# Rescheduling the hand-over from the conv steps to the first expert: transposes, statistics, weight splits and the hidden-layer high halves across PE, ACT and DVE

A Trainium2 kernel in raw Bass, reviewed for correctness before it was run.

## The reference

~~~python
import numpy as np
import jax
import jax.numpy as jnp
def _softmax(x, axis=-1):
    return jax.nn.softmax(x, axis=axis)
def _gelu(x):
    return jax.nn.gelu(x, approximate=True)
def _silu(x):
    return jax.nn.silu(x)
def _sigmoid(x):
    return jax.nn.sigmoid(x)
def _layernorm(x, axis=-1, eps=1e-05):
    m = jnp.mean(x, axis=axis, keepdims=True)
    v = jnp.var(x, axis=axis, keepdims=True)
    return (x - m) / jnp.sqrt(v + eps)
def _scatter_add(tgt, idx, src, axis=0):
    return tgt.at[idx].add(src)
def _segment_sum(src, seg, n):
    return jax.ops.segment_sum(src, seg, n)
kernel_name = 'mk_conv_preact_d4_conv_nchw8_r4_8d78a8'
def setup_inputs(seed: int=0):
    np.random.seed(seed)
    _w = jnp.asarray
    def _rec_inputs():
        import jax
        import jax.numpy as jnp
        _gk = jax.random.key(seed)
        x = -0.0001546 + 1 * jax.random.normal(jax.random.fold_in(_gk, 1), (4, 8, 256, 256), jnp.float32)
        return x
    x = _rec_inputs()
    def _L0_conv_setup():
        import jax, jax.numpy as jnp
        import numpy as np
        key = jax.random.key(seed)
        k1, k2, k3 = jax.random.split(key, 3)
        x = jax.random.normal(k1, (16, 8, 256, 256), dtype=jnp.float32)
        weight = jax.random.normal(k2, (8, 8, 3, 3), dtype=jnp.float32) * 0.1
        bias = jax.random.normal(k3, (8,), dtype=jnp.float32) * 0.1
        return {'x': x, 'weight': weight, 'bias': bias}
    _L0_conv_all = _L0_conv_setup()
    _L0_conv_in = {k: v for k, v in _L0_conv_all.items() if k in ('weight', 'bias')}
    del _L0_conv_all
    def _L1_conv_setup():
        import jax, jax.numpy as jnp
        import numpy as np
        key = jax.random.key(seed)
        k1, k2, k3 = jax.random.split(key, 3)
        x = jax.random.normal(k1, (16, 8, 256, 256), dtype=jnp.float32)
        weight = jax.random.normal(k2, (8, 8, 3, 3), dtype=jnp.float32) * 0.1
        bias = jax.random.normal(k3, (8,), dtype=jnp.float32) * 0.1
        return {'x': x, 'weight': weight, 'bias': bias}
    _L1_conv_all = _L1_conv_setup()
    _L1_conv_in = {k: v for k, v in _L1_conv_all.items() if k in ('weight', 'bias')}
    del _L1_conv_all
    def _L2_conv_setup():
        import jax, jax.numpy as jnp
        import numpy as np
        B, E, N, D, F = (2, 8, 256, 256, 1024)
        key = jax.random.key(seed)
        k_x, k_w1, k_w2 = jax.random.split(key, 3)
        x = jax.random.normal(k_x, (B, E, N, D), dtype=jnp.float32)
        w1 = jax.random.normal(k_w1, (E, D, F), dtype=jnp.float32) * (1.0 / np.sqrt(D))
        b1 = jnp.zeros((E, F), dtype=jnp.float32)
        w2 = jax.random.normal(k_w2, (E, F, D), dtype=jnp.float32) * (1.0 / np.sqrt(F))
        b2 = jnp.zeros((E, D), dtype=jnp.float32)
        return {'x': x, 'w1': w1, 'b1': b1, 'w2': w2, 'b2': b2}
    _L2_conv_all = _L2_conv_setup()
    _L2_conv_in = {k: v for k, v in _L2_conv_all.items() if k in ('w1', 'b1', 'w2', 'b2')}
    del _L2_conv_all
    def _L3_conv_setup():
        import jax, jax.numpy as jnp
        import numpy as np
        key = jax.random.key(seed)
        k1, k2, k3 = jax.random.split(key, 3)
        x = jax.random.normal(k1, (16, 8, 256, 256), dtype=jnp.float32)
        weight = jax.random.normal(k2, (8, 8, 3, 3), dtype=jnp.float32) * 0.1
        bias = jax.random.normal(k3, (8,), dtype=jnp.float32) * 0.1
        return {'x': x, 'weight': weight, 'bias': bias}
    _L3_conv_all = _L3_conv_setup()
    _L3_conv_in = {k: v for k, v in _L3_conv_all.items() if k in ('weight', 'bias')}
    del _L3_conv_all
    return {'x': x, 'L0_conv_weight': _L0_conv_in['weight'], 'L0_conv_bias': _L0_conv_in['bias'], 'L1_conv_weight': _L1_conv_in['weight'], 'L1_conv_bias': _L1_conv_in['bias'], 'L2_conv_w1': _L2_conv_in['w1'], 'L2_conv_b1': _L2_conv_in['b1'], 'L2_conv_w2': _L2_conv_in['w2'], 'L2_conv_b2': _L2_conv_in['b2'], 'L3_conv_weight': _L3_conv_in['weight'], 'L3_conv_bias': _L3_conv_in['bias']}
def reference(x, L0_conv_weight, L0_conv_bias, L1_conv_weight, L1_conv_bias, L2_conv_w1, L2_conv_b1, L2_conv_w2, L2_conv_b2, L3_conv_weight, L3_conv_bias):
    import jax
    import jax.numpy as jnp
    def _L0_conv_ref(x, weight, bias):
        import jax, jax.numpy as jnp
        import numpy as np
        out = jax.lax.conv_general_dilated(x, weight, window_strides=(1, 1), padding=((1, 1), (1, 1)), dimension_numbers=('NCHW', 'OIHW', 'NCHW'))
        return out + bias[None, :, None, None]
    def _L1_conv_ref(x, weight, bias):
        import jax, jax.numpy as jnp
        import numpy as np
        out = jax.lax.conv_general_dilated(x, weight, window_strides=(1, 1), padding=((1, 1), (1, 1)), dimension_numbers=('NCHW', 'OIHW', 'NCHW'))
        return out + bias[None, :, None, None]
    def _L2_conv_ref(x, w1, b1, w2, b2):
        import jax, jax.numpy as jnp
        import numpy as np
        B, E, N, D, F = (2, 8, 256, 256, 1024)
        h = jnp.einsum('bend,edf->benf', x, w1) + b1[None, :, None, :]
        h = jax.nn.gelu(h, approximate=False)
        out = jnp.einsum('benf,efd->bend', h, w2) + b2[None, :, None, :]
        return out
    def _L3_conv_ref(x, weight, bias):
        import jax, jax.numpy as jnp
        import numpy as np
        out = jax.lax.conv_general_dilated(x, weight, window_strides=(1, 1), padding=((1, 1), (1, 1)), dimension_numbers=('NCHW', 'OIHW', 'NCHW'))
        return out + bias[None, :, None, None]
    def _gn(v, G=4, eps=1e-05):
        B_, C_, H_, W_ = v.shape
        g = v.reshape(B_, G, C_ // G, H_, W_)
        m = jnp.mean(g, axis=(2, 3, 4), keepdims=True)
        s = jnp.var(g, axis=(2, 3, 4), keepdims=True)
        return ((g - m) / jnp.sqrt(s + eps)).reshape(v.shape)
    def _ln_c(v, eps=1e-06):
        m = jnp.mean(v, axis=1, keepdims=True)
        s = jnp.var(v, axis=1, keepdims=True)
        return (v - m) / jnp.sqrt(s + eps)
    def _ln_t(v, eps=1e-05):
        m = jnp.mean(v, axis=-1, keepdims=True)
        s = jnp.var(v, axis=-1, keepdims=True)
        return (v - m) / jnp.sqrt(s + eps)
    def _to_tokens(v):
        B_, C_, H_, W_ = v.shape
        return v.reshape(B_, C_, H_ * W_).transpose(0, 2, 1)
    def _from_tokens(t, like):
        B_, C_, H_, W_ = like.shape
        return t.transpose(0, 2, 1).reshape(B_, C_, H_, W_)
    x = x + _L0_conv_ref(_gn(x), L0_conv_weight, L0_conv_bias)
    x = x + _L1_conv_ref(_gn(x), L1_conv_weight, L1_conv_bias)
    x = x + _L2_conv_ref(_gn(x), L2_conv_w1, L2_conv_b1, L2_conv_w2, L2_conv_b2)
    x = x + _L3_conv_ref(_gn(x), L3_conv_weight, L3_conv_bias)
    return x
_drawn_inputs = setup_inputs
def setup_inputs(seed=0):
    import zlib
    import numpy as np
    out = dict(_drawn_inputs(seed))
    spreads = {'L2_conv_b1': (0.0, 0.284), 'L2_conv_b2': (0.0, 0.1)}
    factors = {}
    for name, (base, spread) in spreads.items():
        noise = np.random.default_rng([zlib.crc32(name.encode()), seed]).standard_normal(out[name].shape)
        drawn = base * np.exp(spread * noise) if base else spread * noise
        out[name] = jnp.asarray(drawn.astype(out[name].dtype))
    for name, factor in factors.items():
        out[name] = (out[name] * factor).astype(out[name].dtype)
    return out
~~~

## The kernel before

This version passed the check below.

Parts that the change does not touch are left out, as marked.

~~~python
from contextlib import ExitStack
import concourse.bass as bass
from concourse import mybir
ALU = mybir.AluOpType
ACT = mybir.ActivationFunctionType
F32 = mybir.dt.float32
F16 = mybir.dt.float16
U32 = mybir.dt.uint32
ds = bass.ds
P = 128
NB, NC, NH, NW = 4, 8, 256, 256
R = 8
W2 = 2
HALF_P = NC * R
NT = NH // R
NJ = NW // W2
IMG = NT * NJ
CH = 512
NCH = IMG // CH
TC = CH // NJ
NPR = NCH // 2
QUAD = 4
NQ = NCH // QUAD
PITCH = NJ + 2
GROUP = 2 * R * W2
EPS = 1e-5
NE, NF = 8, 1024
LAST = NE - 2
ENDING = ((LAST, 0, LAST), (LAST + 1, 0, LAST + 1), (LAST, 1, LAST + 2), (LAST + 1, 1, LAST + 3))
FT = NF // P
DH = W2
NPAIR = NB // 2
TT = 2 * NT
XS, WS, HS = 64.0, 256.0, 16.0
HK = 48
KH = HK + 1
ABOVE, BELOW, THIRD, DEAL = 0, 1, 2, 3
SIDE, EDGE, CWN = P, P + HALF_P, P + 2 * HALF_P
RING = 5
G_RING = 4
G2_BANK, TR_BANK, STAT_BANK = 4, 6, 5
L3_BANKS = (1, 2, 3, 0, 4)
WARM_UP = 8
WARM_TILES = 14
THIRDS_BY_ACT = ((0, 0), (11, 0), (11, 1),)
RSTD_STEPS = 3
HALO_HALF = 128
X0_CUTS = (0, 3, 5, 7, 8)
PRODUCTS = ((0, 0), (1, 0), (0, 1))
def pieces(g):
    if g == 0:
        return [(0, 1), (1, 1), (2, 2), (4, 1), (5, 1), (6, 2)]
    return [(0, 2), (2, 2), (4, 1), (5, 1), (6, 2)]
PIECES = [(g, i, n) for g in range(12) for i, n in pieces(g)]
PIECE_OF = {(g, i + k): m for m, (g, i, n) in enumerate(PIECES) for k in range(n)}
FIRST_PIECE = {g: PIECE_OF[g, 0] for g in range(12)}
ORDER = [("c", g, i) for g in range(8) for i in range(NCH)]
ORDER += [("y", b, i) for b in range(3) for i in range(NCH)]
ORDER += [("c", 8, i) for i in range(QUAD)] + [("y", 3, 0), ("y", 3, 1)]
ORDER += [("c", 8, i) for i in range(QUAD, NCH)] + [("y", 3, i) for i in range(2, NCH)]
ORDER += [("c", g, i) for g in range(9, 12) for i in range(NCH)]
X_NEW_AT = {k: n + 1 for n, k in enumerate(ORDER)}
PREPARED = {(6, 0, 1): (0, 1), (6, QUAD, 0): (2, 3), (6, QUAD, 1): (4, 5),
            (7, 0, 0): (6, 7), (7, 0, 1): (8, 9), (7, QUAD, 0): (10, 11),
            (7, QUAD, 1): (12, 13, 14, 15)}
def stat_of_step(g):
    return g if g < 8 else g + 4
def image_of_step(g):
    return g % 4
SLOTS = 3
SLOT = [g % SLOTS for g in range(8)] + [g % SLOTS for g in range(4)]
HAD = [max((f for f in range(g) if SLOT[f] == SLOT[g]), default=None) for g in range(12)]
USES = [SLOT[:g].count(SLOT[g]) for g in range(12)]
def bass_program(nc, x, consts, ones, cw, w1, w2, out):
    ctx = ExitStack()
    def at(name, offset, shape, dt):
        return nc.alloc_sbuf_tensor_at(name, shape, dt, offset=offset)
    def sem(name):
        return nc.alloc_semaphore(name)
    base = (nc.sbuf_base + 31) // 32 * 32
    X_OFF = base
    XY_OFF = X_OFF + NB * IMG * 4
    XN_OFF = XY_OFF + NB * IMG * 4
    XN_SLOT = 2 * NT * PITCH * 2
    HALO_OFF = XN_OFF + 2 * XN_SLOT
    CW_OFF = HALO_OFF + 2 * XN_SLOT
    SCR_OFF = CW_OFF + 3 * 2 * CWN * 2
    C_OFF = SCR_OFF + 2 * 2 * CH * 4
    X = at("X", X_OFF, [P, NB * IMG], F32)
    XT = at("XT", XY_OFF, [P, NPAIR, TT, DH, NC, 2, R], F16)
    YT = at("YT", XY_OFF, [P, NPAIR, TT, DH, NC, R], F32)
    XN = [at(f"XN{s}", XN_OFF + s * XN_SLOT, [P, 2, NT, PITCH], F16) for s in range(2)]
    HALO = [at(f"HALO{s}", HALO_OFF + s * XN_SLOT, [P, 2, NT, PITCH], F16) for s in range(2)]
    THIRD_OFF = XY_OFF + 3 * IMG * 4 - 2 * XN_SLOT
    XN.append(at("XN2", THIRD_OFF, [P, 2, NT, PITCH], F16))
    HALO.append(at("HALO2", THIRD_OFF + XN_SLOT, [P, 2, NT, PITCH], F16))
    HID = [at(f"HID{p}", XN_OFF + p * XN_SLOT, [P, 2, FT, CH], F16) for p in range(NPAIR)]
    W1F = at("W1F", HALO_OFF, [P, DH * NF], F32)
    W1S = at("W1S", HALO_OFF + DH * NF * 4, [P, 2, DH * NF], F16)
    W2F = at("W2F", HALO_OFF + XN_SLOT, [P, FT * NW], F32)
    W2S = at("W2S", HALO_OFF + XN_SLOT + FT * NW * 4, [P, 2, FT * NW], F16)
    PRE = at("PRE", XY_OFF + 3 * IMG * 4, [P, NCH, CH], F32)
    PRE3 = at("PRE3", XN_OFF + XN_SLOT, [P, NCH, CH], F32)
    CWF = at("CWF", XY_OFF, [P, 3, CWN], F32)
    CWT = at("CWT", CW_OFF, [P, 2, 3, CWN], F16)
    SCR = at("SCR", SCR_OFF, [P, 2, 2 * CH], F32)
    o = C_OFF
    CONST = at("CONST", o, [P, 2 * P + (FT + DH) * NE], F32); o += (2 * P + (FT + DH) * NE) * 4
    ST = at("ST", o, [P, 4, NCH, 6], F32); o += 4 * NCH * 6 * 4
    MV = at("MV", o, [P, 16, 2], F32); o += 16 * 2 * 4
    SM = at("SM", o, [P, 16, 5], F32); o += 16 * 5 * 4
    SC = at("SC", o, [P, 16, 2], F32); o += 16 * 2 * 4
    RS = at("RS", o, [P, 8], F32); o += 32
    assert o <= nc.sbuf_usable_end, (o, nc.sbuf_usable_end)
    IDF, GRP, BT = CONST[:, 0:P], CONST[:, P:2 * P], CONST[:, 2 * P:]
    HALF = RS[:, 2:3]
    PS = nc.alloc_psum_tensor("PS", [P, 8 * CH], F32)
    def bank(k, p0=0, p1=P):
        if isinstance(k, int):
            return PS[p0:p1, k * CH:(k + 1) * CH]
        return PS[p0:p1, ds(k * CH, CH)]
    def conv_bank(q):
        return q % RING if q < 8 * NCH else L3_BANKS[(q - 8 * NCH) % RING]
    def stat_psum(n, col):
        k = 0 if n == 13 else STAT_BANK
        return PS[:, k * CH + col:k * CH + col + 1]
    def pre(m):
        return PRE[:, m % NCH] if m < 3 * NCH else PRE3[:, m % NCH]
    def xt_part(m, part):
        b, j = m // NCH, m % NCH
# ... lines 131 to 138 left out
    def x_chunk(b, i, n=1):
        return X[:, b * IMG + i * CH:b * IMG + (i + n) * CH]
    x0_in = [sem(f"x0_in{k}") for k in range(4)]
    x1_in = [sem(f"x1_in{k}") for k in range(2)]
# ... lines 143 to 174 left out
    g1_mm = sem("g1_mm")
    gelu_ok = sem("gelu_ok")
    hid_hi, hid_ok = sem("hid_hi"), sem("hid_ok")
    g2_mm = sem("g2_mm")
    yt_ok = sem("yt_ok")
# ... lines 180 to 204 left out
    def _(sp):
# ... lines 206 to 214 left out
        def halos(g):
            s = SLOT[g]
            if HAD[g] is not None:
                sp.wait_ge(conv_mm, 2 * NCH * (HAD[g] + 1))
            sp.wait_ge(pads_ok[s], 1 if g < 8 else 2)
            sp.wait_ge(zero_ok[s], 2 if g < 8 else 4)
            sp.wait_ge(lo_ok, PIECE_OF[g, QUAD] + 1)
            halo_columns(sp, s, 0, NT // 2, halo_a[s])
            if (g, 0) not in THIRDS_BY_ACT:
# ... lines 224 to 232 left out
        def load_w1(e):
            if e > 0:
                sp.wait_ge(w1_ok, e)
            sp.dma_start(W1F[:], w1[e if e < NE else e - 2]).then_inc(w1_in, 16)
        def load_w2(e):
            if e > 0:
                sp.wait_ge(w2_ok, e)
            sp.dma_start(W2F[:], w2[e if e < NE else e - 2]).then_inc(w2_in, 16)
        for g in range(8):
            halos(g)
# ... lines 243 to 259 left out
    def _(pool):
# ... lines 261 to 267 left out
        def scale_and_bias(n):
# ... lines 269 to 271 left out
            pool.wait_ge(rstd_ok, RSTD_STEPS * n + 1)
            pool.tensor_scalar(t, r0, r0, SM[:, n, 4:5], ALU.mult, ALU.mult).then_inc(rstd_ok, 1)
            pool.wait_ge(rstd_ok, RSTD_STEPS * n + 2)
            pool.tensor_scalar(SC[:, n, 0:1], t, 1.5 * XS, r0, ALU.add, ALU.mult
                               ).then_inc(rstd_ok, 1)
            pool.wait_ge(rstd_ok, RSTD_STEPS * n + 3)
            pool.tensor_tensor(SC[:, n, 1:2], SM[:, n, 3:4], SC[:, n, 0:1], ALU.mult
                               ).then_inc(norm_ok, 1)
        def low_part(m):
# ... lines 281 to 285 left out
            pool.tensor_tensor(XN[s][:, 1, rows, 1:NJ + 1],
                               SCR[:, m % 2, 0:n * CH].rearrange("p (t j) -> p t j", j=NJ),
                               XN[s][:, 0, rows, 1:NJ + 1], ALU.subtract).then_inc(lo_ok, 1)
        def low_parts(g, first=0, last=None):
            for k in range(len(pieces(g)))[first:last]:
                low_part(FIRST_PIECE[g] + k)
        def pre_chunk(m):
# ... lines 293 to 298 left out
            pool.tensor_scalar(pre(m), x_chunk(b, j), SC[:, 8 + b, 0:1], SC[:, 8 + b, 1:2],
                               ALU.mult, ALU.add).then_inc(pre_ok, 1)
        pool.memset(HALF, -0.5).then_inc(half_ok, 1)
        pool.wait_ge(half_ok, 1)
# ... lines 303 to 306 left out
        pool.wait_ge(cw_whole, 1)
        pool.tensor_tensor(CWT[:, 1].rearrange("p l k -> p (l k)"), SCR[:, 0, 0:3 * CWN],
                           CWT[:, 0].rearrange("p l k -> p (l k)"), ALU.subtract
                           ).then_inc(cw_ok, 1)
# ... lines 311 to 345 left out
    def _(act):
# ... lines 347 to 354 left out
        def normalise_piece(m):
# ... lines 356 to 358 left out
            act.activation(XN[s][:, 0, i * TC:(i + n) * TC, 1:NJ + 1],
                           src.rearrange("p (t j) -> p t j", j=NJ), ACT.Identity,
                           bias=SC[:, k, 1:2], scale=SC[:, k, 0:1]).then_inc(hi_ok, 1)
            if m >= 2:
                act.wait_ge(lo_ok, m - 1)
            act.activation(SCR[:, m % 2, 0:n * CH], src, ACT.Identity,
                           bias=SC[:, k, 1:2], scale=SC[:, k, 0:1]).then_inc(xn_ok, 1)
        def slot_free(g):
            act.wait_ge(norm_ok, stat_of_step(g) + 1)
            if HAD[g] is not None:
                s, f = SLOT[g], HAD[g]
                act.wait_ge(conv_mm, 2 * NCH * (f + 1))
                act.wait_ge(halo_a[s], HALO_HALF * USES[g])
                act.wait_ge(halo_b[s], HALO_HALF * USES[g])
            if g == 8:
                act.wait_ge(hid_ok, NE * NPAIR * FT)
            if g in (8, 9):
                act.wait_ge(g2_mm, 4 * (NE - 1) + 2 * (g - 7))
            if g == 10:
                act.wait_ge(ty_mm, 3 * NCH)
        def normalise(g):
            slot_free(g)
            for k in range(len(pieces(g))):
                normalise_piece(FIRST_PIECE[g] + k)
        def xt_high(m):
            act.wait_ge(pre_mm, m + 1)
            act.copy(xt_part(m, 0), tr_bank(m)).then_inc(xt_hi, 1)
        def split_high(src, dst, landed, made, e):
            act.wait_ge(landed, 16 * e + 16)
            act.activation(dst[:, 0], src[:], ACT.Copy, scale=WS).then_inc(made, 1)
        def gelu(e, ft, a):
            act.wait_ge(g1_mm, a + 1)
            act.activation(SCR[:, ft % 2, 0:CH], bank(ft % G_RING), ACT.Gelu,
                           bias=BT[:, ds(e * FT + ft, 1)], scale=1.0 / (XS * WS)
                           ).then_inc(gelu_ok, 1)
        def first_hidden():
            for ft in range(FT):
                if ft == 0:
                    act.wait_ge(lo_ok, FIRST_PIECE[8])
                elif ft >= 2:
                    act.wait_ge(hid_ok, ft - 1)
                gelu(0, ft, ft)
                xt_high(2 * NCH + ft)
                if ft == 3:
                    split_high(W2F, W2S, w2_in, w2_hi, 0)
        def hidden(e, p):
            for ft in range(FT):
                act.wait_ge(hid_ok, e * 16 + p * FT + (ft - 1))
                gelu(e, ft, e * 16 + p * FT + ft)
        def next_w1(e):
            act.wait_ge(g1_mm, e * 16)
            split_high(W1F, W1S, w1_in, w1_hi, e)
        def result(e, p, dh):
            act.wait_ge(g2_mm, e * 4 + (p * DH + dh + 1))
            act.activation(
                yt_part(e, p, dh),
                bank(G2_BANK + dh).rearrange("p (t r) -> p t r", r=R),
                ACT.Identity, bias=BT[:, ds(e * DH + (NE * FT + dh), 1)],
                scale=1.0 / (HS * WS)).then_inc(yt_ok, 1)
        def results(e):
            for p in range(NPAIR):
                for dh in range(DH):
                    result(e, p, dh)
        act.wait_ge(cw_in, 16)
        act.activation(CWT[:, 0], CWF[:], ACT.Copy, scale=WS).then_inc(cw_hi, 1)
        act.activation(SCR[:, 0, 0:3 * CWN], CWF[:].rearrange("p l k -> p (l k)"), ACT.Copy,
                       scale=WS).then_inc(cw_whole, 1)
        act.wait_ge(cst_in, 16)
        act.wait_ge(cw_ok, 1)
        slot_free(0)
        for k in range(5):
            normalise_piece(k)
        act.wait_ge(lo_ok, PIECE_OF[0, QUAD] + 1)
        halo_thirds(act, 0, 0, NT // 2, halo_a[0])
        normalise_piece(5)
        for g in range(1, 8):
            normalise(g)
        for m in range(2 * NCH):
            xt_high(m)
            if m == NCH + 1:
# ... lines 439 to 458 left out
        def ending_hidden(k):
# ... lines 460 to 462 left out
            for ft in range(FT):
                a = 16 * LAST + FT * k + ft
                act.wait_ge(hid_ok, a - 1)
                gelu(e, ft, a)
                if p == 1:
                    act.wait_ge(gelu_ok, a + 1)
                    act.activation(HID[k % 2][:, 0, ft], SCR[:, ft % 2, 0:CH], ACT.Copy, scale=HS
                                   ).then_inc(hid_hi, 1)
            if k + 1 < len(ENDING):
                act.wait_ge(g1_mm, 16 * LAST + FT * (k + 1))
                split_high(W1F, W1S, w1_in, w1_hi, load + 1)
        def ending_result(k, dh):
            e, p, _ = ENDING[k]
            act.wait_ge(g2_mm, 4 * LAST + 2 * k + dh + 1)
            act.activation(
                yt_part(e, p, dh),
                bank(G2_BANK + dh).rearrange("p (t r) -> p t r", r=R),
                ACT.Identity, bias=BT[:, e * DH + NE * FT + dh:e * DH + NE * FT + dh + 1],
                scale=1.0 / (HS * WS)).then_inc(yt_ok, 1)
        for k in range(len(ENDING) - 1):
            ending_hidden(k)
# ... lines 484 to 494 left out
        def store(b):
            for i in range(0, NCH, 2):
                act.wait_ge(x_new, X_NEW_AT["c", 8 + b, i + 1])
                act.dma_start(out[b][:, i * CH:(i + 2) * CH], x_chunk(b, i, 2)
                              ).then_inc(out_done, 16)
        def last_thirds(half):
# ... lines 501 to 503 left out
            act.wait_ge(conv_mm, 2 * NCH * (HAD[11] + 1))
            act.wait_ge(lo_ok, PIECE_OF[11, NCH - 1 if half else QUAD] + 1)
            halo_thirds(act, s, half * NT // 2, (half + 1) * NT // 2, (halo_a, halo_b)[half][s])
        for g in range(9, 11):
# ... lines 508 to 518 left out
    def _(dve):
# ... lines 520 to 523 left out
        def aggregate(n):
            dve.wait_ge(bn_ok, bn_count[0])
            dve.bn_aggr(MV[:, n], ST[:, n % 4].rearrange("p c s -> p (c s)")
                        ).then_inc(mv_ok, 1)
        def deviation(n):
            dve.wait_ge(mean_mm, n + 1)
            mean = stat_psum(n, 0)
            dve.tensor_tensor(SM[:, n, 0:1], MV[:, n, 0:1], mean, ALU.subtract
                              ).then_inc(dev_ok, 1)
            dve.tensor_scalar(SM[:, n, 3:4], mean, -1.0, None, ALU.mult).then_inc(dev_ok, 1)
            dve.wait_ge(dev_ok, 2 * n + 2)
            dve.scalar_tensor_tensor(out=SM[:, n, 1:2], in0=SM[:, n, 0:1],
                                     scalar=SM[:, n, 0:1], in1=MV[:, n, 1:2],
                                     op0=ALU.mult, op1=ALU.add).then_inc(spread_ok, 1)
        def variance(n):
            dve.wait_ge(var_mm, n + 1)
            dve.tensor_scalar(SM[:, n, 2:3], stat_psum(n, 1), EPS, None, ALU.add
                              ).then_inc(var_ok, 1)
            dve.tensor_scalar(SM[:, n, 4:5], stat_psum(n, 1), EPS, -0.5 * XS, ALU.add, ALU.mult
                              ).then_inc(var_ok, 1)
        def input_stats(b, i):
# ... lines 545 to 547 left out
            elif b == 1:
                dve.wait_ge(x1_in[i // 4], 16)
            else:
                dve.wait_ge(x2_in if b == 2 else x3_in, 16)
            stats_chunk(b, x_chunk(b, i), i)
        def conv_update(g, i):
            q, xc = NCH * g + i, x_chunk(image_of_step(g), i)
            dve.wait_ge(conv_mm, 4 * (q // 2 + 1))
            dve.scalar_tensor_tensor(out=xc, in0=bank(conv_bank(q)), scalar=1.0 / (XS * WS),
                                     in1=xc, op0=ALU.mult, op1=ALU.add).then_inc(x_new, 1)
        def conv_stats(g, i):
            dve.wait_ge(x_new, X_NEW_AT["c", g, i])
            stats_chunk(4 + g, x_chunk(image_of_step(g), i), i)
        def xt_low(m):
            dve.wait_ge(xt_hi, m + 1)
            dve.tensor_tensor(xt_part(m, 1), tr_bank(m), xt_part(m, 0), ALU.subtract
                              ).then_inc(xt_lo, 1)
        def mlp_chunk(b, i):
            m = NCH * b + i
            xc = x_chunk(b, i)
            dve.wait_ge(ty_mm, m + 1)
            dve.tensor_tensor(xc, bank(TR_BANK + m % 2), xc, ALU.add).then_inc(x_new, 1)
            dve.wait_ge(x_new, X_NEW_AT["y", b, i])
            stats_chunk(12 + b, xc, i)
        def split_low(src, dst, landed, high, made, e):
            dve.wait_ge(landed, 16 * e + 16)
            dve.wait_ge(high, e + 1)
            dve.scalar_tensor_tensor(out=dst[:, 1], in0=src[:], scalar=WS, in1=dst[:, 0],
                                     op0=ALU.mult, op1=ALU.subtract).then_inc(made, 1)
        for i in range(NCH):
            input_stats(0, i)
        aggregate(0)
        deviation(0)
        variance(0)
        for i in range(NCH):
            input_stats(1, i)
        aggregate(1)
        for n in (1, 2):
            for i in range(NCH):
                input_stats(n + 1, i)
                if i == 0:
                    deviation(n)
                if i == 2:
                    variance(n)
            aggregate(n + 1)
        for g in range(8):
            for i in range(0, NCH, QUAD):
                for m in PREPARED.get((g, i, 0), ()):
                    xt_low(m)
                for k in range(QUAD):
                    conv_update(g, i + k)
                if i > 0:
                    variance(3 + g)
                for m in PREPARED.get((g, i, 1), ()):
                    xt_low(m)
                for k in range(QUAD):
                    conv_stats(g, i + k)
                if i == 0:
                    deviation(3 + g)
                if (g, i) == (7, 0):
                    split_low(W1F, W1S, w1_in, w1_hi, w1_ok, 0)
            aggregate(4 + g)
        def hidden(e, p, extra=None, first=False):
            if not first:
                dve.wait_ge(g2_mm, e * 4 + (2 * p - 2))
            for ft in range(FT):
                a = e * 16 + (p * FT + ft)
                dve.wait_ge(gelu_ok, a + 1)
                dve.tensor_scalar(HID[p][:, 0, ft], SCR[:, ft % 2, 0:CH], HS, None, ALU.mult
                                  ).then_inc(hid_hi, 1)
                dve.wait_ge(hid_hi, a + 1)
                dve.scalar_tensor_tensor(out=HID[p][:, 1, ft], in0=SCR[:, ft % 2, 0:CH],
                                         scalar=HS, in1=HID[p][:, 0, ft], op0=ALU.mult,
                                         op1=ALU.subtract).then_inc(hid_ok, 1)
                if extra is not None:
                    extra(ft)
        def next_w1(e):
            split_low(W1F, W1S, w1_in, w1_hi, w1_ok, e)
        def w2_parts(e):
            split_low(W2F, W2S, w2_in, w2_hi, w2_ok, e)
        def in_first(ft):
            xt_low(2 * NCH + ft)
            if ft == 3:
                deviation(11)
            if ft == 5:
                variance(11)
                w2_parts(0)
        hidden(0, 0, in_first, first=True)
        for j in range(NCH):
            xt_low(3 * NCH + j)
        dve.wait_ge(pre_mm, NB * NCH)
        hidden(0, 1, first=True)
        next_w1(1)
        with dve.Fori(1, LAST) as e:
            w2_parts(e)
            for p in range(NPAIR):
                hidden(e, p)
            next_w1(e + 1)
        def ending_hidden(k, extra=None):
            e, p, load = ENDING[k]
            dve.wait_ge(g2_mm, 4 * LAST + 2 * k - 2)
            for ft in range(FT):
                a = 16 * LAST + FT * k + ft
                if p == 0:
                    dve.wait_ge(gelu_ok, a + 1)
                    dve.tensor_scalar(HID[k % 2][:, 0, ft], SCR[:, ft % 2, 0:CH], HS, None,
                                      ALU.mult).then_inc(hid_hi, 1)
                dve.wait_ge(hid_hi, a + 1)
                dve.scalar_tensor_tensor(out=HID[k % 2][:, 1, ft], in0=SCR[:, ft % 2, 0:CH],
                                         scalar=HS, in1=HID[k % 2][:, 0, ft], op0=ALU.mult,
                                         op1=ALU.subtract).then_inc(hid_ok, 1)
                if extra is not None:
                    extra(ft)
            if k + 1 < len(ENDING):
                next_w1(load + 1)
        def in_third(ft):
            if ft in (4, 7):
                mlp_chunk(0, (4, 7).index(ft))
        def in_fourth(ft):
            if ft == 2:
                mlp_chunk(1, 2)
                variance(12)
            if ft in (4, 6):
                mlp_chunk(1, ft // 2 + 1)
        w2_parts(LAST)
        ending_hidden(0)
        w2_parts(LAST + 1)
        ending_hidden(1)
        w2_parts(LAST + 2)
        ending_hidden(2, in_third)
        for i in range(2, NCH):
# ... lines 679 to 681 left out
        mlp_chunk(1, 1)
        deviation(12)
        w2_parts(LAST + 3)
        ending_hidden(3, in_fourth)
        for i in range(5, NCH):
            mlp_chunk(1, i)
        aggregate(13)
        deviation(13)
        variance(13)
        for i in range(NCH):
            mlp_chunk(2, i)
        aggregate(14)
        def last_updates(g, i, n):
            for k in range(QUAD):
                conv_update(g, i + k)
                if n is not None and k == 0:
                    deviation(n)
                if n is not None and k == 1:
                    variance(n)
        last_updates(8, 0, 14)
        mlp_chunk(3, 0)
        mlp_chunk(3, 1)
        last_updates(8, QUAD, None)
        for i in range(2, NCH):
            mlp_chunk(3, i)
        aggregate(15)
        for g in range(9, 12):
            for i in range(0, NCH, QUAD):
                last_updates(g, i, 15 if (g, i) == (9, 0) else None)
    @block.tensor
    def _(pe):
        def group_mean(n):
# ... lines 714 to 716 left out
            elif n == 13:
                pe.wait_ge(gelu_ok, NE * NPAIR * FT)
            elif n == 14:
                pe.wait_ge(yt_ok, 4 * NE)
# ... lines 721 to 728 left out
        def centre(g, i):
            s, l, q = SLOT[g], g // 4, NCH * g + i
            if 8 * NCH <= q < 8 * NCH + RING:
                pe.wait_ge(gelu_ok, NE * NPAIR * FT)
                if i == 3:
                    pe.wait_ge(var_ok, 2 * 14)
# ... lines 735 to 746 left out
        def sides(g, i, part, w, signal=None):
            s, l, k = SLOT[g], g // 4, conv_bank(NCH * g + i)
            rows, last = slice(i * TC, (i + 1) * TC), signal is conv_mm
            odd = pe.matmul(bank(k, HALF_P, P), CWT[0:HALF_P, w, l, SIDE:EDGE],
                            XN[s][0:HALF_P, part, rows, 2:NJ + 2], start=False, stop=last)
            even = pe.matmul(bank(k, 0, HALF_P), CWT[HALF_P:P, w, l, SIDE:EDGE],
                             XN[s][HALF_P:P, part, rows, 0:NJ], start=False, stop=last)
            if signal is not None:
                even.then_inc(signal, 1)
                odd.then_inc(signal, 1)
        def halo(g, i, part, w, signal=None):
# ... lines 758 to 762 left out
            odd = pe.matmul(bank(k, HALF_P, P), CWT[HALF_P:HALF_P + kh, w, l, EDGE:CWN],
                            HALO[s][HALF_P:HALF_P + kh, part, rows, 0:NJ],
                            start=False, stop=last)
            if signal is not None:
                even.then_inc(signal, 1)
                odd.then_inc(signal, 1)
        def tiles(g, i0):
            arrived = halo_a if i0 == 0 else halo_b
            pe.wait_ge(arrived[SLOT[g]], HALO_HALF * (USES[g] + 1))
            crossed = 2 * (NCH * g + i0)
            for a, b, signal in ((0, 1, cross_mm), (2, 3, cross_mm),
                                 (1, 0, conv_mm), (3, 2, conv_mm)):
                if signal is conv_mm:
                    crossed += 4
                    pe.wait_ge(cross_mm, crossed)
                for n, (part, w) in enumerate(PRODUCTS):
                    sides(g, i0 + a, part, w, signal if n == 2 else None)
                    halo(g, i0 + b, part, w, signal if n == 2 else None)
        def before_step(g):
            if g == 0:
                pe.wait_ge(cw_ok, 1)
            pe.wait_ge(pads_ok[SLOT[g]], 1 if g < 8 else 2)
            pe.wait_ge(zero_ok[SLOT[g]], 2 if g < 8 else 4)
            pe.wait_ge(ones_in[SLOT[g]], 16 if g < 8 else 32)
        def pre_transposes(m):
            pe.wait_ge(pre_ok, m + 1)
            if m >= 2:
# ... lines 790 to 795 left out
        def result_transposes(b, i):
            m = NCH * b + i
            if m < 2:
                pe.wait_ge(xt_lo, NB * NCH)
                pe.wait_ge(yt_ok, 4 * NE - 4)
            else:
                pe.wait_ge(x_new, X_NEW_AT["y", (m - 2) // NCH, (m - 2) % NCH])
            if b >= 2:
# ... lines 804 to 810 left out
        def hidden(e, p, between=None, part_of_end=None):
            for ft in range(FT):
                if part_of_end is None:
                    a, load = e * 16 + (p * FT + ft), e
                else:
                    a, load = 16 * LAST + FT * part_of_end + ft, ENDING[part_of_end][2]
                if isinstance(e, int) and a < G_RING:
                    pe.wait_ge(x_new, X_NEW_AT["c", 7, NCH - G_RING + a])
                else:
                    pe.wait_ge(gelu_ok, a - (G_RING - 1))
                if ft == 0:
                    pe.wait_ge(w1_ok, load + 1)
                    if isinstance(e, int) and e == 0:
                        pe.wait_ge(xt_lo, 2 * NCH * (p + 1))
                n = 0
                for h in range(DH):
                    for part, w in ((0, 0), (1, 0), (0, 1)):
                        if isinstance(e, int):
                            rhs = XT[:, p, :, h, e, part, :]
                        else:
                            rhs = XT[:, p, :, h, ds(e, 1), part, :].rearrange(
                                "p t e r -> p t (e r)")
# ... lines 833 to 837 left out
                mm.then_inc(g1_mm, 1)
                if between is not None:
                    between(ft)
        def output(e, p, h, between=None, part_of_end=None):
            k = p * DH + h
            if part_of_end is None:
                done, ready, load, slot = e * 4 + k, e * 16 + p * FT, e, p
            else:
                done, ready = 4 * LAST + 2 * part_of_end + h, 16 * LAST + FT * part_of_end
                load, slot = ENDING[part_of_end][2], part_of_end % 2
            if isinstance(e, int) and 4 * e + k < 2:
                pe.wait_ge(var_ok, 2 * 12)
            else:
                pe.wait_ge(yt_ok, done - 1)
            if part_of_end == 3 and h == 1:
                pe.wait_ge(var_ok, 2 * 13)
            for ft in range(FT):
                if h == 0:
                    pe.wait_ge(hid_ok, ready + (ft + 1))
                if ft == 0 and h == 0:
                    pe.wait_ge(w2_ok, load + 1)
                for part, w in ((0, 0), (1, 0), (0, 1)):
                    mm = pe.matmul(bank(G2_BANK + h),
                                   W2S[:, w, ft * NW + h * P:ft * NW + (h + 1) * P],
                                   HID[slot][:, part, ft],
                                   start=(ft == 0 and part == 0 and w == 0),
                                   stop=(ft == FT - 1 and w == 1))
                if between is not None:
                    if ft == FT - 1:
                        mm.then_inc(g2_mm, 1)
                    between(ft)
            if between is None:
                mm.then_inc(g2_mm, 1)
        def expert(e):
            for p in range(NPAIR):
                hidden(e, p)
            for p in range(NPAIR):
                for h in range(DH):
                    output(e, p, h)
        pe.wait_ge(cst_in, 16)
        group_mean(0)
        group_variance(0)
        for _ in range(WARM_UP):
            pe.matmul(PS[:, 0:P], GRP, IDF, start=True, stop=True)
        for g in range(8):
            before_step(g)
            for i in range(0, NCH, QUAD):
                for k in range(QUAD):
                    centre(g, i + k)
                    if (g, i, k) in ((0, 0, 1), (0, 0, 3)):
                        group_mean((k + 1) // 2)
                        group_variance((k + 1) // 2)
                        for _ in range(WARM_TILES // 2):
                            pe.matmul(bank(TR_BANK), CWT[:, 0, 0, 0:P], XN[0][:, 0, 0:TC, 1:NJ + 1],
                                      start=True, stop=True)
                if i > 0:
                    group_mean(3 + g)
                for m in PREPARED.get((g, i, 0), ()):
                    pre_transposes(m)
                tiles(g, i)
                if i > 0:
                    group_variance(3 + g)
                for m in PREPARED.get((g, i, 1), ()):
                    pre_transposes(m)
        def in_first_hidden(ft):
            pre_transposes(2 * NCH + ft)
            if ft == 3:
                group_mean(11)
            if ft == 5:
                group_variance(11)
        def in_first_output(ft):
            steps = [2, 4, 5, 7, 9, 10, 12, 13]
            if h * FT + ft in steps:
                pre_transposes(3 * NCH + steps.index(h * FT + ft))
        hidden(0, 0, in_first_hidden)
        for h in range(DH):
            output(0, 0, h, in_first_output)
        hidden(0, 1)
        for h in range(DH):
            output(0, 1, h)
        with pe.Fori(1, LAST) as e:
            expert(e)
        def in_third_hidden(ft):
            if ft in (4, 7):
                result_transposes(0, (4, 7).index(ft))
        def in_third_output(ft):
            m = 2 + (h * FT + ft) // 2
            if ft % 2:
                result_transposes(m // NCH, m % NCH)
        def in_fourth_hidden(ft):
            if ft == 0:
                group_mean(12)
            if ft in (2, 4, 6):
                result_transposes(1, 1 + ft // 2)
            if ft == 2:
                group_variance(12)
        def in_fourth_output(ft):
            if h == 0 and ft in (1, 3, 5):
                result_transposes(1, 5 + ft // 2)
            if h == 1 and ft == 2:
                group_mean(13)
            if h == 1 and ft == 5:
                group_variance(13)
        between = ((None, None), (None, None), (in_third_hidden, in_third_output),
                   (in_fourth_hidden, in_fourth_output))
# ... lines 943 to 949 left out
        def last_centres(g, i, n):
            if n is not None:
                group_mean(n)
            for k in range(QUAD):
                centre(g, i + k)
                if n is not None and k == 0:
                    group_variance(n)
        results(2, 0, 1)
# ... lines 958 to 961 left out
        results(2, 6, 7)
        last_centres(8, QUAD, 14)
        results(3, 0, 1)
        tiles(8, QUAD)
        results(3, 2, 5)
        before_step(9)
        last_centres(9, 0, None)
        results(3, 6, 7)
        tiles(9, 0)
        last_centres(9, QUAD, 15)
        tiles(9, QUAD)
        for g in range(10, 12):
            before_step(g)
            for i in range(0, NCH, QUAD):
                last_centres(g, i, None)
                tiles(g, i)
    ctx.close()
CONVS = ("L0", "L1", "L3")
def conv_bands(np, weights, biases):
    bands = np.zeros((3, P, CWN), np.float32)
    for l in range(3):
# ... lines 983 to 993 left out
        for wo in range(W2):
            for below in range(2):
                ro, ky = (R - 1, 2) if below else (0, 0)
                for wi in range(W2):
                    r0 = (BELOW if below else ABOVE) + DEAL * NC * wi
                    edge[wo, r0:r0 + DEAL * NC:DEAL, :, ro] = taps[:, ky, wi - wo + 1]
                r0 = THIRD + DEAL * NC * below
# ... lines 1001 to 1006 left out
def kernel(**inputs):
# ... lines 1008 to 1027 left out
    t = {name: nc.dram_tensor(name, a.shape, F16 if name == "ones" else F32,
                              kind="ExternalInput").ap() for name, a in arrays.items()}
    out = nc.dram_tensor("out", (NB, P, IMG), F32, kind="ExternalOutput").ap()
# ... lines 1031 to 1035 left out
~~~

## The change

The change smooths the passage from conv steps 6 and 7 into the first expert of the MLP. The preparatory transposes get a third place, between the second and third centre matmuls of a quad, so that no group of four piles up after the last tiles. On DVE, the deviation for steps 6 and 7 moves ahead of the chunk statistics, and step 7 gathers all eight chunks of statistics at its end. In the first hidden pass ACT takes over the fp16 high half for the last four feature tiles, while the W2 split and statistic 11 move earlier.

~~~diff
--- before.py
+++ after.py
@@ -59,11 +59,11 @@
 ORDER += [("c", 8, i) for i in range(QUAD)] + [("y", 3, 0), ("y", 3, 1)]
 ORDER += [("c", 8, i) for i in range(QUAD, NCH)] + [("y", 3, i) for i in range(2, NCH)]
 ORDER += [("c", g, i) for g in range(9, 12) for i in range(NCH)]
 X_NEW_AT = {k: n + 1 for n, k in enumerate(ORDER)}
-PREPARED = {(6, 0, 1): (0, 1), (6, QUAD, 0): (2, 3), (6, QUAD, 1): (4, 5),
-            (7, 0, 0): (6, 7), (7, 0, 1): (8, 9), (7, QUAD, 0): (10, 11),
-            (7, QUAD, 1): (12, 13, 14, 15)}
+PREPARED = {(6, 0, 2): (0, 1), (6, QUAD, 1): (2, 3), (6, QUAD, 2): (4, 5),
+            (7, 0, 1): (6, 7), (7, 0, 2): (8, 9), (7, QUAD, 0): (10, 11),
+            (7, QUAD, 1): (12, 13), (7, QUAD, 2): (14, 15)}
 def stat_of_step(g):
     return g if g < 8 else g + 4
 def image_of_step(g):
     return g % 4
@@ -397,10 +397,16 @@
                     act.wait_ge(lo_ok, FIRST_PIECE[8])
                 elif ft >= 2:
                     act.wait_ge(hid_ok, ft - 1)
                 gelu(0, ft, ft)
+                if ft >= FT // 2:
+                    act.wait_ge(gelu_ok, ft + 1)
+                    if ft == FT // 2:
+                        act.wait_ge(hid_ok, ft)
+                    act.activation(HID[0][:, 0, ft], SCR[:, ft % 2, 0:CH], ACT.Copy, scale=HS
+                                   ).then_inc(hid_hi, 1)
                 xt_high(2 * NCH + ft)
-                if ft == 3:
+                if ft == 1:
                     split_high(W2F, W2S, w2_in, w2_hi, 0)
         def hidden(e, p):
             for ft in range(FT):
                 act.wait_ge(hid_ok, e * 16 + p * FT + (ft - 1))
@@ -591,31 +597,36 @@
                     variance(n)
             aggregate(n + 1)
         for g in range(8):
             for i in range(0, NCH, QUAD):
-                for m in PREPARED.get((g, i, 0), ()):
-                    xt_low(m)
+                for place in range(2):
+                    for m in PREPARED.get((g, i, place), ()):
+                        xt_low(m)
                 for k in range(QUAD):
                     conv_update(g, i + k)
                 if i > 0:
                     variance(3 + g)
-                for m in PREPARED.get((g, i, 1), ()):
+                for m in PREPARED.get((g, i, 2), ()):
                     xt_low(m)
-                for k in range(QUAD):
-                    conv_stats(g, i + k)
-                if i == 0:
+                if i == 0 and g >= 6:
                     deviation(3 + g)
                 if (g, i) == (7, 0):
                     split_low(W1F, W1S, w1_in, w1_hi, w1_ok, 0)
+                else:
+                    for k in range(0 if g < 7 else -QUAD, QUAD):
+                        conv_stats(g, i + k)
+                if i == 0 and g < 6:
+                    deviation(3 + g)
             aggregate(4 + g)
         def hidden(e, p, extra=None, first=False):
             if not first:
                 dve.wait_ge(g2_mm, e * 4 + (2 * p - 2))
             for ft in range(FT):
                 a = e * 16 + (p * FT + ft)
-                dve.wait_ge(gelu_ok, a + 1)
-                dve.tensor_scalar(HID[p][:, 0, ft], SCR[:, ft % 2, 0:CH], HS, None, ALU.mult
-                                  ).then_inc(hid_hi, 1)
+                if extra is None or ft < FT // 2:
+                    dve.wait_ge(gelu_ok, a + 1)
+                    dve.tensor_scalar(HID[p][:, 0, ft], SCR[:, ft % 2, 0:CH], HS, None, ALU.mult
+                                      ).then_inc(hid_hi, 1)
                 dve.wait_ge(hid_hi, a + 1)
                 dve.scalar_tensor_tensor(out=HID[p][:, 1, ft], in0=SCR[:, ft % 2, 0:CH],
                                          scalar=HS, in1=HID[p][:, 0, ft], op0=ALU.mult,
                                          op1=ALU.subtract).then_inc(hid_ok, 1)
@@ -626,13 +637,14 @@
         def w2_parts(e):
             split_low(W2F, W2S, w2_in, w2_hi, w2_ok, e)
         def in_first(ft):
             xt_low(2 * NCH + ft)
+            if ft == 2:
+                deviation(11)
             if ft == 3:
-                deviation(11)
-            if ft == 5:
+                w2_parts(0)
+            if ft == 4:
                 variance(11)
-                w2_parts(0)
         hidden(0, 0, in_first, first=True)
         for j in range(NCH):
             xt_low(3 * NCH + j)
         dve.wait_ge(pre_mm, NB * NCH)
@@ -883,28 +895,31 @@
             before_step(g)
             for i in range(0, NCH, QUAD):
                 for k in range(QUAD):
                     centre(g, i + k)
+                    if k == 1:
+                        for m in PREPARED.get((g, i, 0), ()):
+                            pre_transposes(m)
                     if (g, i, k) in ((0, 0, 1), (0, 0, 3)):
                         group_mean((k + 1) // 2)
                         group_variance((k + 1) // 2)
                         for _ in range(WARM_TILES // 2):
                             pe.matmul(bank(TR_BANK), CWT[:, 0, 0, 0:P], XN[0][:, 0, 0:TC, 1:NJ + 1],
                                       start=True, stop=True)
                 if i > 0:
                     group_mean(3 + g)
-                for m in PREPARED.get((g, i, 0), ()):
+                for m in PREPARED.get((g, i, 1), ()):
                     pre_transposes(m)
                 tiles(g, i)
                 if i > 0:
                     group_variance(3 + g)
-                for m in PREPARED.get((g, i, 1), ()):
+                for m in PREPARED.get((g, i, 2), ()):
                     pre_transposes(m)
         def in_first_hidden(ft):
             pre_transposes(2 * NCH + ft)
-            if ft == 3:
+            if ft == 2:
                 group_mean(11)
-            if ft == 5:
+            if ft == 4:
                 group_variance(11)
         def in_first_output(ft):
             steps = [2, 4, 5, 7, 9, 10, 12, 13]
             if h * FT + ft in steps:
~~~

## The check

The check is the build for the chip, then a run in the instruction-level simulator with its race detector on. The run must end, and the outputs must be finite and agree with the reference within bounds. The ways it can end:

A. it passes
B. a data race: two accesses to the same memory (SBUF, PSUM or DRAM) that nothing orders, a PSUM bank conflict among them
C. a semaphore race: a wait that different increments can meet, or an increment or clear that is not ordered with a wait and can change what the wait sees
D. deadlock or hang: instructions wait on each other for ever, whether the build finds the cycle, the simulator stops, or the run times out
E. NaN or inf turns up in an output or on the way
F. wrong values: finite, but they differ from the reference by more than the check allows
G. a read of memory that was never written or still holds another tile's data, or an access out of bounds
H. the build refuses the kernel: no space, an operand or instruction that the hardware rules do not allow, or a check of the builder such as low-precision accumulation
I. the chip stops the program with an error

## The review, before the run

**hid_hi with two producers (least trusted).** In the first pass DVE makes increments 1 to 4 (`ft < FT // 2`) and ACT makes 5 to 8.
- Before its first copy ACT runs `act.wait_ge(hid_ok, ft)` with ft = 4. The fourth `hid_ok` comes from DVE's low-half op, which itself waited for `hid_hi` 4, so ACT cannot satisfy an earlier wait.
- DVE waits for 8 at ft = 7 before `hidden(0, 1, first=True)` makes increment 9. The order is total.
- `extra` is passed only to `hidden(0, 0, in_first, first=True)`, so no other call loses its DVE high half.

**SCR.** ACT reads what its own gelu wrote after `act.wait_ge(gelu_ok, ft + 1)`. DVE no longer waits for `gelu_ok` at ft 4 to 7, but `hid_hi` a+1 comes from the ACT copy that did. Gelu ft+2 reuses the buffer after `hid_ok` ft+1. That increment follows DVE's read and, through `hid_hi`, ACT's copy.

**HID[0] over XN0.** ACT writes it after `g1_mm`, which follows every step 6 and 7 matmul in PE order. The pool's last `lo_ok` is waited for at ft 0. PE reads after `hid_ok`, which follows `hid_hi`. Expert 1 rewrites after `g2_mm`. Copy with scale HS into fp16 is the operation `ending_hidden` already uses.

**Transposes.** The new keys list m = 0 to 15 once, ascending, and PE and DVE visit the places in the same order. The old places 0 and 1 become 1 and 2. Only 10 to 13 really move. Place 0 touches TR banks 6 and 7, while open conv groups sit in banks 0 to 4.

**Deadlock at (7,0)/(7,QUAD).**
- DVE runs updates 0 to 3, `xt_low` 8 and 9, then `deviation(10)`, which needs `group_mean(10)`.
- PE reaches that after centres 4 and 5, transposes 10 and 11, and centres 6 and 7. With two TR banks, the banks of transposes 10 and 11 need only `xt_low` 8 and 9, already issued. Centres 6 and 7 (q = 62, 63) need the updates of q = 57, 58, which are (7,1) and (7,2).
- Transposes 12 and 13 come after `group_mean(10)`, so `xt_low` 10 and 11 can follow `deviation(10)` and the W1 split.
- The omitted pool sequence must supply chunks 12 and 13 before `scale_and_bias(10)`. Both belong to image 1, whose scale is statistic 9, so this is the natural order.

**Step 6.** `deviation(9)` waits for `group_mean(9)`, which needs `aggregate(9)` from step 5 and not the delayed statistics.

**Statistics.** At (7,0) none are taken. At (7,QUAD) `range(-QUAD, QUAD)` gives chunks 0 to 7, each once, before `aggregate(11)`. For g < 7 it is still four per quad. The `x_new` order is unchanged, so `X_NEW_AT` holds. `variance(n-1)` still precedes `aggregate(n)`, which protects the statistic bank.

**First hidden pass.**
- `group_mean(11)` and `deviation(11)` pair at ft 2; `group_variance(11)` and `variance(11)` pair at ft 4. `pre_transposes(20)` needs `xt_low(18)`, done at ft 2.
- ACT's wait for `hid_ok` 4 needs DVE past `deviation(11)` but not past `w2_parts(0)`.
- `w2_parts(0)` at ft 3 needs ACT's split at ft 1, which needs only the W2 load.
- Bank 5 passes to G2 after `var_ok` 24, which is `variance(11)`'s second increment.

**W2S over HALO1.** The ACT split follows `g1_mm` 2 and the W2 load. Step 7's halo reads are earlier in PE order.

**Shapes, space, numerics.** No allocation or operand shape changes. The high half is the same product rounded to fp16, and the low half is still taken against the stored value.

Chances: A 88%, B 3%, C 2%, D 4%, E 0.5%, F 1%, G 0.5%, H 0.5%, I 0.5%.

Forecast: A.

## The result

The version passed the check. It also gave the right result on a Trainium2 chip.

## An earlier try

An earlier version of this change failed with a semaphore race:

~~~text
SemaphoreRace: Activation (I-1050) increments semaphore 157:hid_hi from 4 to 5 and is not ordered after DVE (I-2083)'s wait for it >= 4, which can be met by DVE (I-2081) (incremented it to 4) and also by this update: on hardware the wait may pass after either.
~~~

From that version to this one:

~~~diff
--- before.py
+++ after.py
@@ -394,18 +394,20 @@
         def first_hidden():
             for ft in range(FT):
                 if ft == 0:
                     act.wait_ge(lo_ok, FIRST_PIECE[8])
                 elif ft >= 2:
                     act.wait_ge(hid_ok, ft - 1)
                 gelu(0, ft, ft)
                 if ft >= FT // 2:
                     act.wait_ge(gelu_ok, ft + 1)
+                    if ft == FT // 2:
+                        act.wait_ge(hid_ok, ft)
                     act.activation(HID[0][:, 0, ft], SCR[:, ft % 2, 0:CH], ACT.Copy, scale=HS
                                    ).then_inc(hid_hi, 1)
                 xt_high(2 * NCH + ft)
                 if ft == 1:
                     split_high(W2F, W2S, w2_in, w2_hi, 0)
         def hidden(e, p):
             for ft in range(FT):
                 act.wait_ge(hid_ok, e * 16 + p * FT + (ft - 1))
                 gelu(e, ft, e * 16 + p * FT + ft)
~~~

## Which parts matter

Each of these was run through the same check:

- the change without its part at lines 63 to 65 (from `PREPARED = {(6, 0, 1): (0, 1), (6, QUAD, 0): (2, 3), (6, QUAD, 1): (4,`) of the kernel before: passed the check
- the change without its part at lines 401 to 596 (from `xt_high(2 * NCH + ft)`) of the kernel before: deadlocked ("DeadlockException: Deadlock detected! / simulate(): machine quiescent with 37 timeline(s) still parked — deadlock: /   core 0 I-1000: parked on SemWait { wait: SyncWait { sync_type: semaphore, id: 148, ant_name: Some("pre_mm"), wait_mode: sem_ge_imm, wait_value: Some(5), wait_reg: None }, receive_overhead_ns: 8 }")
- the change without its part at lines 615 to 634 (from `dve.wait_ge(gelu_ok, a + 1)`) of the kernel before: failed with a data race ("RaceCondition: Single-core race (core 0) / WRITE(HID0_58) without proper synchronization with prior op WRITE(HID0_58) which is Activation instruction #122, but this WRITE is only synchronized with Activation instructions through #121. / Prior Instruction I-1051 : ACT Activation wait:S[hid_ok]>=4 out=[dt.float16@HID0_58_set+2048:[[8192, 128], [1, 512]]] in=[dt.float32@SCR_68_set:[[2048, 128], [1, 512]], 0, 16, 0] func=ActivationFunctionType.Copy  update:S[hid_hi]++1")

## Why

**`hid_hi` with two producers.** In the first hidden pass DVE makes increments 1 to 4 and ACT makes 5 to 8. DVE's fourth low half waits with `dve.wait_ge(hid_hi, a + 1)` at a = 3, for the value 4.

Without the inserted wait, ACT at ft = 4 had only passed `act.wait_ge(hid_ok, ft - 1)`, that is 3. Three low halves are then done, so only three increments are certain. ACT's copy could supply the fourth, and DVE could subtract a high half of tile 3 not yet written. The earlier try failed on exactly this: ACT's increment "from 4 to 5" was not ordered after DVE's wait for 4.

The line `act.wait_ge(hid_ok, ft)` at ft = 4 closes it. The fourth `hid_ok` comes from the low half that follows that wait.

ACT's later copies need no such line. Increments 5 to 8 come from one engine in order, so the wait for 5 is first met by the right copy. At the far end DVE waits for 8 before `hidden(0, 1, first=True)` makes 9.

**One writer per HID tile.** `if extra is None or ft < FT // 2` removes DVE's high half where ACT makes it. With that part left out, the run failed with a race of two writes to HID0. The printed ACT write starts at element 2048, which is 4 × 512, tile ft = 4 of part 0. DVE's wait for `gelu_ok` covers the gelu but not ACT's copy after it. In the version as written, the wait for `hid_hi` covers the copy, and the gelu before it.

**Transposes.** PE and DVE must both visit every place of `PREPARED`. PE makes transposes 2 and 3 at (6, QUAD, 1), then 4 at (6, QUAD, 2). With lines 401 to 596 reverted, DVE reads only places 0 and 2, so `xt_low(2)` and `xt_low(3)` vanish.

The run stopped with a wait for `pre_mm` 5, the value in `act.wait_ge(pre_mm, m + 1)` for m = 4. In code order, ACT's `xt_high(4)` comes after its `xt_high(3)` and waits for PE's transposes 4. DVE reaches `xt_low(4)` after `xt_low(1)` and waits for ACT's `xt_hi` 5.

PE has yet to finish transposes 4. Their bank is that of m = 2, whose release is the missing `xt_low(2)`. The wait for it falls in lines left out, so this last link is inferred. `for place in range(2)` keeps the cycle open. ACT's `first_hidden` comes later in its code, so this run says nothing about that function.

The new placement itself is not needed for correctness: with the old `PREPARED` table and the new loops, the check passed.

**Statistics and step 7.** DVE skips the chunk statistics at (7, 0), and `range(-QUAD, QUAD)` with i = QUAD takes chunks 0 to 7 once each before `aggregate(11)`. A start of 0 there would lose four chunks (not run). `deviation(10)` and the W1 split need nothing from the delayed chunks, because statistic 10 was aggregated in step 6.

**Shared buffers.** ACT's copy reads SCR after `act.wait_ge(gelu_ok, ft + 1)`. The gelu two tiles later waits for the low half that reads the same buffer.

**What is not settled.** No run isolates the delayed statistics, the earlier deviations, or the W2 split at ft 1 and 3. The run that reverted lines 615 to 634 also restored the old places of `deviation(11)`, `variance(11)` and `w2_parts(0)`, but its report names only the HID race. Those rest on reading and on the pass of the whole version.

## On a chip

This version also gave the right result on a Trainium2 chip, but one result does not cover every timing. The tool message for the earlier try says that on hardware the wait "may pass after either" increment, so a count with two unordered producers could come out right in one run and wrong in another; that a second chip run would differ is supported by nothing shown.

## The review in hindsight

The forecast was right. The step that decided it was the first one: "Before its first copy ACT runs `act.wait_ge(hid_ok, ft)` with ft = 4", followed back through DVE's fourth low half to its wait for `hid_hi` 4. The earlier try lacked exactly that line and failed there, so the place given the least trust was the right one.

The check that PE and DVE visit the places in the same order was also worth making, as the run that deadlocked when DVE skipped place 1 shows. The remark that only transposes 10 to 13 move is correct when old and new keys are compared, and the run with the old table passed.

A small gap is that the review did not say why the wait is needed only at ft = 4. From then on all increments up to 8 come from ACT in order, so no other producer can meet DVE's waits.

## What to carry to other kernels

When part of a loop's work moves to another engine but keeps counting on the same semaphore, find the first increment of the new producer and show that it cannot meet any wait meant for the old producer's increments, on whichever engine, in place of one of them; check any hand-back in the same way. Check also that the old writer is removed on exactly the trips the new one takes, and that the remaining reader waits for the new writer's own signal or for one that follows it. When several engines walk one schedule table, confirm that each visits every key, because a skipped key on one engine stopped the others.
